# A change to a kernel

A Trainium2 kernel in raw Bass. Each change is traced through the code before it is run; then its result is given, and at the end why.

## The inputs

From the reference program:

~~~python
kernel_name = 'mk_adj_preln_d2_adj_r2_f3b90c'
~~~

The reference program's inputs, by name, type and shape:

~~~text
x: float32 [8192, 128]
adj: float32 [8192, 8192]
L0_gnn_weight: float32 [128, 128]
L0_gnn_att_weight: float32 [4, 64]
L1_gnn_W_msg: float32 [128, 128]
L1_gnn_b_msg: float32 [128]
L1_gnn_W_ih: float32 [384, 128]
L1_gnn_W_hh: float32 [384, 128]
L1_gnn_b_ih: float32 [384]
L1_gnn_b_hh: float32 [384]
~~~

## The kernel

This version passes the check below. Parts that the changes do not touch are left out, as marked.

~~~python
from contextlib import ExitStack
import numpy as np
import concourse.bass as bass
from concourse import mybir
F32 = mybir.dt.float32
BF16 = mybir.dt.bfloat16
I32 = mybir.dt.int32
ALU = mybir.AluOpType
ACT = mybir.ActivationFunctionType
AX = mybir.AxisListType
P = 128
N, D = 8192, 128
# ... lines 13 to 15 left out
G = 4
NG = T // G
# ... lines 18 to 22 left out
IBITS = 10
WORDS = 592
HALF = WORDS // 2
LAST = N - (BITS - 1) * WORDS
CUT = (0, BITS // 2 * WORDS, N)
PIECE = CUT[1]
SEG = [(0, HALF // 2), (HALF // 2, HALF)]
CAND = 4 * 8
LEVELS = 3
K = 16
KR = K - 2
NEI0 = (127 + IBITS) * WORDS
W_DMAS = 4
A_DMAS = 2 * H
B_DMAS = 7
XC = 16
HN = N // 2
E2 = 10
# ... lines 41 to 47 stand in the diff
def gat_gru_kernel(nc, x, adj, weight, att, W_msg, b_msg, W_ih, W_hh, b_ih, b_hh, out):
    ctx = ExitStack()
    with ctx:
        def sb(name, shape, dt=F32):
            return ctx.enter_context(nc.sbuf_tensor(name, shape, dt))
        def sem(name):
            return ctx.enter_context(nc.semaphore(name))
        wh_table = nc.dram_tensor("wh_table", [N, TW], F32, kind="Internal").ap()
        g_table = nc.dram_tensor("g_table", [N, D], F32, kind="Internal").ap()
        adj_values = adj.rearrange("i (j o) -> (i j) o", o=1)
# ... lines 58 to 64 left out
        idx2 = sb("idx2", [P, NG, E2], I32)
        val2 = sb("val2", [P, NG, E2])
        edge_row2 = sb("edge_row2", [P, NG, E2])
# ... lines 68 to 71 left out
        ones_f = sb("ones_f", [P, P])
        shift = sb("shift", [P, P])
        wrap = sb("wrap", [P, P])
        pid_low = sb("pid_low", [P, 1])
        ones1 = sb("ones1", [P, 1])
        pid = sb("pid", [P, 1])
# ... lines 78 to 80 left out
        tri = sb("tri", [P, P])
# ... lines 82 to 91 left out
        adj_in = sb("adj_in", [P, SLOTS, PIECE])
# ... lines 93 to 97 left out
        nbr = sb("nbr", [P, G, K])
        first2 = sb("first2", [P, G, 2])
        send = sb("send", [P, G, K])
# ... lines 101 to 109 left out
        logit_c = scr[:, 0:G * K * H].rearrange("p (g k h) -> p g k h", g=G, k=K)
        recv = sb("recv", [P, G, K])
# ... lines 112 to 115 left out
        checks = sb("checks", [P, 5, NG])
        over = sb("over", [P, 14])
        unsure = sb("unsure", [P, NG, E2])
        late = sb("late", [P, G, K])
        count = sb("count", [P, 3, G])
        total = sb("total", [P, G])
        spill = sb("spill", [P, 2, G])
        base2 = sb("base2", [P, 2, G + 1])
        off2 = sb("off2", [P, 2, 2, G])
        valid2 = sb("valid2", [P, 2, G + 1])
        send2 = sb("send2", [P, G, C2])
        dsend = sb("dsend", [P, G, C2])
        dsend_over = sb("dsend_over", [P, G - 1, C2])
        after_off = sb("after_off", [P, 2, 2 * G, P])
        place2 = sb("place2", [P, 2, G + 1])
        edge_j2 = sb("edge_j2", [P, E2])
        row_f2 = sb("row_f2", [P, E2])
        row_i2 = sb("row_i2", [P, E2], I32)
        val_idx2 = sb("val_idx2", [P, 2, E2], I32)
        over1 = sb("over1", [P, 1])
        empty = sb("empty", [P, 2 * T])
        over_f = sb("over_f", [1, 1])
        over_i = sb("over_i", [1, 1], I32)
        valid = sb("valid", [P, 2, G, K])
# ... lines 140 to 142 left out
        ownT = sb("ownT", [P, 2, G, P])
# ... lines 144 to 146 left out
        pen = sb("pen", [P, G, K])
# ... lines 148 to 168 left out
        sel2 = st0[:].rearrange("p t s -> p (t s)")[:, 0:E2 * K].rearrange("p (e k) -> p e k", e=E2)
        picked2 = st0[:].rearrange("p t s -> p (t s)")[:, E2 * K:2 * E2 * K].rearrange("p (e k) -> p e k", e=E2)
# ... lines 171 to 194 left out
        late_arena2 = after_off[:].rearrange("p h k r -> p (h k r)")
# ... lines 196 to 226 left out
        gen_u = adj_in[:, 3, 9 * P:10 * P]
        gen_out = adj_in[:, 3, 10 * P:11 * P]
        gen_cols = adj_in[:, 3, 11 * P:19 * P].rearrange("p (k i) -> p k i", k=2 * H)
        ps = ctx.enter_context(nc.psum_tensor("ps", [P, 8, 512], F32))
        ps_small = ps[:, 4, :]
        ps_off = ps_small[:, 0:G]
        ps_recv = ps_small[:, 16:16 + G * K].rearrange("p (g k) -> p g k", g=G)
        ps_pm = ps_small[:, 96:96 + G * 2 * H].rearrange("p (g k) -> p g k", g=G)
        ps_c = ps_small[:, 160:160 + G * KR * (H + 1)].rearrange("p (g k c) -> p g k c", g=G, k=KR)
# ... lines 236 to 248 stand in the diff
        w_in = sem("w_in")
        adj_sem = [sem(f"adj_in{i}") for i in range(SLOTS)]
        iota_done = sem("iota_done")
        const_done = sem("const_done")
        var_done = sem("var_done")
        sd_done = sem("sd_done")
        ln0_done = sem("ln0_done")
        wtr_done = sem("wtr_done")
        wtr_out = sem("wtr_out")
# ... lines 258 to 261 left out
        table_rows = sem("table_rows")
# ... lines 263 to 265 left out
        whbar_done = sem("whbar_done")
# ... lines 267 to 279 left out
        off2_mm = sem("off2_mm")
# ... lines 281 to 368 left out
        def unit(q, h):
            return q if h and q < PRE else (PRE + q if q < PRE else 2 * q + 1 - h)
        def group_of(n):
            return n if n < PRE else (n - PRE if n < 2 * PRE else n // 2)
        def turn_bank(q):
            return 4 if q in (4, 9) else 7
        def schedule(eng, body):
            for s in range(NG):
                do = "".join(k for n, k in enumerate("ctbg") if 0 <= s - n < NG)
                body(s, s % 2, do)
        with nc.Block() as block:
# ... lines 380 to 392 left out
            def _(pool):
# ... lines 394 to 416 left out
                def values(s):
                    pool.wait_ge(idx2_done, s + 1)
                    for k in range(E2):
# ... lines 420 to 424 left out
                def early_rows(q):
                    n = unit(q, 1)
                    for k in range(5):
                        nc.gpsimd.indirect_dma_start(
                            out=edges_in[:, n % RING2, k, :], out_offset=None, in_=g_table[0:HN, :],
                            in_offset=bass.IndirectOffsetOnAxis(ap=idx2[:, q, 5 + k:6 + k], axis=0),
                        ).then_inc(edges_landed[n % RING2], 16)
                for q in range(NG):
                    pool.wait_ge(table_rows, q + 1)
                    pool.dma_start(wh_rows[:, tiles(q * G), :], t_bufs[q % TBUFS]).then_inc(table_out[q % TBUFS], 16)
                for n in range(TBUFS):
                    pool.wait_ge(table_out[n], 16 * ((NG - 1 - n) // TBUFS + 1))
                rows(0)
                for s in range(1, NG - 1):
                    values(s - 1)
                    rows(s)
# ... lines 441 to 453 stand in the diff
                act.dma_start(wx[:, 0:D], weight).then_inc(w_in, 16)
                act.dma_start(w_raw[:, 0, :], W_msg).then_inc(w_in, 16)
                act.dma_start(w_raw[:, 1:4, :], W_ih.rearrange("(c p) d -> p c d", p=P)).then_inc(w_in, 16)
                act.dma_start(w_raw[:, 4:7, :], W_hh.rearrange("(c p) d -> p c d", p=P)).then_inc(w_in, 16)
                for c in range(1, T // XC, 2):
                    act.dma_start(x1[:, c * XC:(c + 1) * XC, :], x_rows[:, c * XC:(c + 1) * XC, :]).then_inc(x_in[c], 16)
                def deviation0(c):
                    act.wait_ge(var_done, c + 1)
                    nc.scalar.activation(sd0[:, c * XC:(c + 1) * XC], var0[:, c * XC:(c + 1) * XC], ACT.Sqrt, bias=epsc[:, 0:1]) \
# ... lines 463 to 469 left out
                def indicate(s, t, half):
# ... lines 471 to 476 left out
                    nc.scalar.activation(ind[:, t % 2, a:b], adj_in[:, slot, 0:b - a].bitcast(I32), ACT.Relu, bias=1.0, scale=-1.0,
                                         accum_out=empty[:, bass.ds(tile * 2 + half, 1)]).then_inc(ind_done, 1)
# ... lines 479 to 485 left out
                def h2_columns(s):
                    act.wait_ge(h2tr_mm, s + 1)
                    nc.scalar.copy(hT[:, 0], ps_tr).then_inc(h2T_done, 1)
                def message_out(s, par):
                    act.wait_ge(g_mm, s + 1)
                    if not isinstance(s, int) or s >= 2:
                        act.wait_ge(g_out[par], (s - par) * 8)
                    nc.scalar.copy(g_buf[:, par, :, 0:D], ps_tr).then_inc(g_copied, 1)
                    act.wait_ge(g_copied, s + 1)
                    act.dma_start(g_rows[:, tiles(s * G), :], g_buf[:, par, :, 0:D]).then_inc(g_out[par], 16)
                def spread(s):
                    act.wait_ge(pm_done, s + 1)
                    nc.scalar.copy(pm3[:, :, 0, :], pm[:])
                    nc.scalar.copy(pm3[:, :, 1, :], pm[:])
                    act.wait_ge(pm_mm, s + 1)
                    nc.scalar.copy(pm3[:, :, 2, :], ps_pm).then_inc(pm3_done, 1)
# ... lines 502 to 504 left out
                def exps(s):
                    act.wait_ge(lg_done, s + 1)
                    nc.scalar.activation(ex[:], lg[:], ACT.Exp).then_inc(ex_done, 1)
# ... lines 508 to 510 left out
                def normed(q):
                    if q >= 2:
                        act.wait_ge(turned2, q - 1)
                    for t in range(G):
                        ins = nc.scalar.activation(h2r[:, q % 2, t, :], x1[:, q * G + t, :], ACT.Relu,
                                                   bias=nmr1[:, q * G + t:q * G + t + 1], scale=rs1[:, q * G + t:q * G + t + 1])
                    ins.then_inc(h2r_done, 1)
# ... lines 518 to 522 left out
                def body(s, par, do):
# ... lines 524 to 546 left out
                    if "g" in do:
                        h2_columns(s - 3)
# ... lines 549 to 552 left out
                    if "g" in do:
                        message_out(s - 3, 1 - par)
                    if "c" in do:
                        scan(3, 0)
                    if "b" in do:
                        spread(s - 2)
                    if "c" in do:
                        scan(3, 1)
                    if "b" in do:
                        exps(s - 2)
                schedule(act, body)
                normed(0)
                normed(1)
# ... lines 566 to 591 stand in the diff
                message_out(NG - 1, (NG - 1) % 2)
            @block.tensor
            def _(pe):
                pe.wait_ge(const_done, 2)
                pe.wait_ge(w_in, W_DMAS * 16)
                nc.tensor.transpose(ps[:, 5, 0:P], wx[:, 0:D], ident[:]).then_inc(wtr_done, 1)
                for c in range(7):
                    ins = nc.tensor.transpose(ps[:, 6 + c // 4, (c % 4) * P:(c % 4 + 1) * P], w_raw[:, c, :], ident[:])
                ins.then_inc(wtr_done, 1)
                pe.wait_ge(att_in, A_DMAS * 16)
# ... lines 602 to 611 left out
                def project(q):
                    pe.wait_ge(hT_done, q + 1)
                    if q >= 1:
                        pe.wait_ge(table_rows, q)
# ... lines 616 to 619 left out
                def mean_row():
                    pe.wait_ge(hbar_done, 1)
                    pe.wait_ge(table_rows, NG)
# ... lines 623 to 650 left out
                def rest_logits(s, par, busy):
                    pe.wait_ge(crest_done, s + 1)
                    if busy:
                        pe.wait_ge(recv_done, s + 2)
                    for t in range(G):
                        ins = nc.tensor.matmul(ps_c[:, t].rearrange("p k c -> p (k c)"), ownT[:, par, t, :],
                                               cm_rest[:, t].rearrange("p k c -> p (k c)"), start=True, stop=True)
                    ins.then_inc(c_mm, 1)
                def list_places(s, busy):
# ... lines 660 to 662 left out
                    nc.tensor.matmul(ps_off, tri[:], rest[:], start=True, stop=True).then_inc(off_done, 1)
                def maxima(s, par):
                    pe.wait_ge(pm_done, s + 1)
                    for t in range(G):
                        ins = nc.tensor.matmul(ps_pm[:, t, :], own[:, par, t, :], pm[:, t, :], start=True, stop=True)
                    ins.then_inc(pm_mm, 1)
# ... lines 669 to 673 left out
                def aggregate(s, par):
                    pe.wait_ge(weighted, s + 1)
                    for t in range(G):
                        o = ps[:, 5 + t // 2, (t % 2) * TW:(t % 2 + 1) * TW]
                        nc.tensor.matmul(o, ident[:], rows_in[:, par, t, 0, :], start=True, stop=False)
                        nc.tensor.matmul(o, ident[:], rows_in[:, par, t, 1, :], start=False, stop=False)
                        ins = nc.tensor.matmul(o, ownT[:, par, t, :], rows_in[:, par, t, 2, :], start=False, stop=True)
                    ins.then_inc(agg_mm, 1)
                def message_columns(s):
                    pe.wait_ge(h2_done, s + 1)
                    if not isinstance(s, int) or s >= 1:
                        pe.wait_ge(g_copied, s)
                    for t in range(G):
                        ins = nc.tensor.transpose(ps_tr[:, t, :], h2[:, t, :], ident[:])
                    ins.then_inc(h2tr_mm, 1)
                def message_rows(s):
                    pe.wait_ge(h2T_done, s + 1)
                    for t in range(G):
                        ins = nc.tensor.matmul(ps_tr[:, t, :], hT[:, 0, t, :], wT[:, 0, :], start=True, stop=True)
# ... lines 693 to 722 stand in the diff
                    if "g" in do:
                        aggregate(s - 3, 1 - par)
                    if "c" in do:
                        pack(s, 0)
                    if "b" in do:
                        send_lists2(s - 2)
                    if "t" in do:
                        list_places(s - 1, "g" in do)
                    if "c" in do:
# ... lines 732 to 736 left out
                    if "g" in do:
                        message_rows(s - 3)
                    if "c" in do:
                        pack(s, 2)
                    if "b" in do:
                        rest_logits(s - 2, par, "t" in do)
                    if "t" in do:
                        places2(s - 1)
                    if "b" in do:
                        maxima(s - 2, par)
                    if "t" in do:
                        neighbours2(s - 1)
                    if "c" in do:
                        pack(s, 3)
                def turn2(q):
                    pe.wait_ge(h2r_done, q + 1)
                    if q == 0:
                        pe.wait_ge(seg_done, T)
                    if q >= 2:
                        pe.wait_ge(cols2_done, q - 1)
                    for t in range(G):
# ... lines 758 to 786 stand in the diff
                pe.wait_ge(over_done, 1)
                nc.tensor.transpose(ps[0:1, 3, 0:P], over1[:], ident[:]).then_inc(over_mm, 1)
            @block.vector
            def _(dve):
                V = nc.vector
                steps = [0]
                def link(ins):
                    steps[0] += 1
                    ins.then_inc(dve_step, 1)
                    dve.wait_ge(dve_step, steps[0])
# ... lines 797 to 815 left out
                V.tensor_copy(pid[:], pid_i[:])
# ... lines 817 to 821 left out
                for t in range(G):
                    V.tensor_scalar(iota1[:, t * P:(t + 1) * P], iota[:], float(t * P + 1), None, ALU.add)
                V.memset(ones_f[:], 1.0)
                V.memset(count[:], 0.0)
                V.memset(base2[:], -float(P))
                V.tensor_scalar(pid_low[:], pid[:], -float(P), None, ALU.add)
                V.tensor_scalar(pid1[:], pid[:], 1.0, None, ALU.add)
                V.tensor_scalar(ident[:], iota[:], pid[:, 0:1], None, ALU.is_equal)
                link(V.tensor_scalar(tri[:], iota[:], pid[:, 0:1], None, ALU.is_gt))
                V.tensor_scalar(shift[:], iota[:], pid1[:, 0:1], None, ALU.is_equal)
                V.tensor_scalar(wrap[:], iota1[:, 0:P], pid_low[:, 0:1], 2.0, ALU.subtract, ALU.is_equal)
                for b in range(BITS):
                    V.tensor_scalar(bit_w[:, b, :], ident[:], -float(1 << (b + IBITS)), None, ALU.mult)
                for t in range(G):
                    V.tensor_copy(send[:, t, K - 1:K], pid1[:])
                    ins = V.tensor_scalar(send2[:, t, C2 - 1:C2], pid1[:], float(t * P), None, ALU.add)
# ... lines 838 to 843 left out
                def variance0(c):
# ... lines 845 to 850 left out
                    V.tensor_tensor(half, st[:, :, 1], st[:, :, 4], ALU.subtract)
# ... lines 852 to 867 left out
                def table(q):
# ... lines 869 to 874 left out
                    V.tensor_copy(t_bufs[q % TBUFS].rearrange("p (b t) c -> p b t c", b=2), v[:, :, :, 0:TW]) \
                        .then_inc(table_rows, 1)
                def mean_row():
                    dve.wait_ge(hT_done, NG)
                    link(V.tensor_reduce(hbar[:], hsum[:], AX.X, ALU.add))
# ... lines 880 to 896 left out
                def woven(m):
# ... lines 898 to 908 left out
                    if m == 15:
                        dve.wait_ge(whbar_mm, 1)
                        V.tensor_copy(whbar[:], ps[:, 5, 0:D]).then_inc(whbar_done, 1)
# ... lines 912 to 918 left out
                def decode(s):
                    dve.wait_ge(seg_done, s * G + G)
                    link(V.tensor_scalar(cand_i[:], cand[:], 0.0, None, ALU.max))
                    V.tensor_scalar(word_i[:], cand_i[:], (1 << IBITS) - 1, None, ALU.bitwise_and)
                    link(V.tensor_scalar(bits_i[:], cand_i[:], ((1 << BITS) - 1) << IBITS, None, ALU.bitwise_and))
                    link(V.tensor_copy(bits[:], bits_i[:]))
                    for n in range(LEVELS):
                        V.tensor_scalar(top[:].bitcast(I32), bits[:].bitcast(I32), 0x7F800000, None, ALU.bitwise_and)
                        link(V.tensor_scalar(expo[:], bits[:].bitcast(I32), 23, None, ALU.logical_shift_right))
                        V.scalar_tensor_tensor(out=taken[:, :, n * CAND:(n + 1) * CAND], in0=expo[:], scalar=float(WORDS),
                                               in1=word_i[:], op0=ALU.mult, op1=ALU.add)
                        link(V.tensor_tensor(bits[:], bits[:], top[:], ALU.subtract))
                    V.tensor_reduce(checks[:, 0, bass.ds(s, 1)], bits[:].rearrange("p g c -> p (g c)"), AX.X, ALU.max)
                    link(V.tensor_reduce(checks[:, 1, bass.ds(s, 1)], cand[:].rearrange("p g (s e) -> p (g s) e", e=8)[:, :, 7],
                                         AX.X, ALU.max))
                def list_neighbours(s, par):
# ... lines 935 to 943 left out
                    V.tensor_scalar(valid[:, par], nbr[:], float(NEI0), None, ALU.is_ge)
                    V.tensor_scalar(send[:, :, 0:KR], nbr[:, :, 2:K], float(NEI0), 0.0, ALU.subtract, ALU.max)
                    link(V.tensor_scalar(first2[:], nbr[:, :, 0:2], float(NEI0), None, ALU.subtract))
                    V.tensor_reduce(checks[:, 2, bass.ds(s, 1)], nbr[:, :, K - 1], AX.X, ALU.max)
                    V.tensor_reduce(rest[:], valid[:, par, :, 2:K], AX.X, ALU.add).then_inc(rest_done, 1)
                def list_edges(s, par):
# ... lines 950 to 952 left out
                    V.tensor_reduce(checks[:, 3, bass.ds(s, 1)], list_end[:], AX.X, ALU.max)
# ... lines 954 to 956 left out
                    for t in range(G):
                        ins = V.scalar_tensor_tensor(out=own[:, par, t, :], in0=iota[:], scalar=list_end[:, t:t + 1],
                                                     in1=below[:, t, :], op0=ALU.is_lt, op1=ALU.subtract)
                    ins.then_inc(own_done, 1)
                def edge_indices(s, par):
                    dve.wait_ge(recv_done, s + 1)
                    V.tensor_scalar(valid3[:, par, :, 2], recv[:, :, K - 1], 0.0, None, ALU.is_gt)
                    V.tensor_copy(valid3[:, par, :, 0:2], valid[:, par, :, 0:2])
                    link(V.tensor_scalar(place[:], recv[:, :, KR], -1.0, pid[:, 0:1], ALU.mult, ALU.add))
                    link(V.tensor_tensor(sel[:, par], iota[:, 0:KR].unsqueeze(1).to_broadcast([P, G, KR]),
                                         place[:].unsqueeze(2).to_broadcast([P, G, KR]), ALU.is_equal))
                    link(V.tensor_tensor(picked[:], sel[:, par], recv[:, :, 0:KR], ALU.mult))
                    V.tensor_copy(idx[:, :, 0:2], first2[:])
                    link(V.tensor_reduce(edge_j[:], picked[:], AX.X, ALU.add))
                    V.scalar_tensor_tensor(out=idx[:, :, 2], in0=valid3[:, par, :, 2], scalar=-1.0, in1=edge_j[:], op0=ALU.add, op1=ALU.add) \
                        .then_inc(idx_done, 1)
                    for t in range(G):
                        ins = V.tensor_scalar(ownT[:, par, t, :], iota1[:, 0:P], recv[:, t, K - 1:K], None, ALU.is_equal)
                    link(ins)
                def child_logits(s, par):
                    dve.wait_ge(gathered[par], (s - par) * (3 * G * 8) + 3 * G * 16)
                    mask = valid3[:, par]
                    V.tensor_tensor(cm[:, :, :, 0:H], rows_in[:, par, :, :, D:TW],
                                    mask.unsqueeze(3).to_broadcast([P, G, 3, H]), ALU.mult)
                    link(V.tensor_copy(cm[:, :, :, H], mask))
                    V.tensor_tensor(cm_rest[:], sel[:, par].unsqueeze(3).to_broadcast([P, G, KR, H + 1]),
                                    cm[:, :, 2, :].unsqueeze(2).to_broadcast([P, G, KR, H + 1]), ALU.mult) \
                        .then_inc(crest_done, 1)
                def row_maximum(s, par):
                    dve.wait_ge(c_mm, s + 1)
                    V.tensor_scalar(pen[:, :, 0:2], valid3[:, par, :, 0:2], -1.0, BIG, ALU.add, ALU.mult)
                    link(V.tensor_scalar(pen[:, :, 2:K], ps_c[:, :, :, H], -1.0, BIG, ALU.add, ALU.mult))
                    V.tensor_tensor(logit_c[:, :, 0:2, :], cm[:, :, 0:2, 0:H],
                                    pen[:, :, 0:2].unsqueeze(3).to_broadcast([P, G, 2, H]), ALU.add)
                    link(V.tensor_tensor(logit_c[:, :, 2:K, :], ps_c[:, :, :, 0:H],
                                         pen[:, :, 2:K].unsqueeze(3).to_broadcast([P, G, KR, H]), ALU.add))
                    V.tensor_copy(pm[:, :, 0:H], parent[:, tiles(s * G), :])
                    link(V.tensor_reduce(cmax[:], logit_c[:].rearrange("p g k h -> p g h k"), AX.X, ALU.max))
                    link(V.tensor_tensor(smax[:], cmax[:], pm[:, :, 0:H], ALU.add))
                    V.scalar_tensor_tensor(out=pm[:, :, H:2 * H], in0=smax[:], scalar=ALPHA, in1=smax[:],
                                           op0=ALU.mult, op1=ALU.max).then_inc(pm_done, 1)
                def edge_logits(s, par):
                    dve.wait_ge(pm3_done, s + 1)
                    lgv = lg[:].rearrange("p (g k) h -> p g k h", g=G)
                    link(V.tensor_tensor(lgv, rows_in[:, par, :, :, D:TW], pm3[:, :, :, 0:H], ALU.add))
                    link(V.scalar_tensor_tensor(out=lg2[:], in0=lg[:], scalar=ALPHA, in1=lg[:], op0=ALU.mult, op1=ALU.max))
                    link(V.tensor_tensor(lgv, lg2[:].rearrange("p (g k) h -> p g k h", g=G), pm3[:, :, :, H:2 * H], ALU.subtract))
                    V.tensor_scalar(lg[:], lg[:], 0.0, None, ALU.min).then_inc(lg_done, 1)
                def weigh(s, par):
                    dve.wait_ge(ex_done, s + 1)
                    r = rows_in[:, par].rearrange("p g k c -> p (g k) c")
                    link(V.tensor_tensor(r[:, :, D:TW], ex[:],
                                         valid3[:, par].rearrange("p g k -> p (g k)").unsqueeze(2).to_broadcast([P, 3 * G, H]), ALU.mult))
                    rf = r[:, :, 0:D].rearrange("p e (h f) -> p e h f", h=H)
                    V.tensor_tensor(rf, rf, r[:, :, D:TW].unsqueeze(3).to_broadcast([P, 3 * G, H, F]), ALU.mult) \
                        .then_inc(weighted, 1)
# ... lines 1013 to 1036 left out
                    link(V.reciprocal(rs1[:, tiles(s * G)], sd[:]))
                    V.scalar_tensor_tensor(out=nmr1[:, tiles(s * G)], in0=mv[:, :, 0], scalar=-1.0, in1=rs1[:, tiles(s * G)], op0=ALU.mult, op1=ALU.mult) \
                        .then_inc(ln2_done, 1)
                def halves(a):
                    return a.rearrange("p (h g) -> p h g", h=2)
                def count2(s, par):
                    link(V.tensor_scalar(late[:], nbr[:], float(NEI0 + HN), None, ALU.is_ge))
                    V.tensor_reduce(total[:], valid[:, par], AX.X, ALU.add)
                    link(V.tensor_reduce(count[:, 1, :], late[:], AX.X, ALU.add))
                    V.tensor_tensor(count[:, 2, :], total[:], count[:, 1, :], ALU.subtract).then_inc(counted2, 1)
# ... lines 1047 to 1055 stand in the diff
                    V.tensor_scalar(valid2[:, :, G], base2[:, :, G], pid_low[:, 0:1], None, ALU.is_gt)
                    V.tensor_reduce(checks[:, 4, s:s + 1], base2[:, :, G], AX.X, ALU.max)
                    V.scalar_tensor_tensor(out=off2[:, :, 1, :], in0=off2[:, :, 0, :], scalar=float(P), in1=base2[:, :, 0:G], op0=ALU.max, op1=ALU.add)
                    V.tensor_tensor(send2[:, :, K + 2:K + 4].rearrange("p g h -> p h g"), send2[:, :, K:K + 2].rearrange("p g h -> p h g"),
                                    base2[:, :, 0:G], ALU.add).then_inc(send2_done, 1)
                def differences2(s):
# ... lines 1062 to 1082 stand in the diff
                    V.tensor_copy(idx2[:, s, :], edge_j2[:])
                    link(V.tensor_scalar(row_i2[:], row_f2[:], -1.0, None, ALU.add))
                    link(V.tensor_scalar(row_i2[:], row_i2[:], int(np.log2(N)), None, ALU.logical_shift_left))
                    if s >= 2:
                        dve.wait_ge(values_in[s % 2], 16 * E2 * (s // 2))
                    V.tensor_tensor(val_idx2[:, s % 2, :], row_i2[:], idx2[:, s, :], ALU.bitwise_or).then_inc(idx2_done, 1)
                    V.memset(unsure[:, s, :], 0.0).then_inc(list2_read, 1)
                def body(s, par, do):
                    early = isinstance(s, int) and s < 2
                    if "g" in do:
                        weigh(s - 3, 1 - par)
# ... lines 1094 to 1112 left out
                    if "t" in do:
                        list_edges(s - 1, 1 - par)
                        count2(s - 1, 1 - par)
                    if "c" in do:
                        search(s, 1)
                    if "b" in do:
                        child_logits(s - 2, par)
                    if early:
                        woven(s * 2 * G + 4)
                        woven(s * 2 * G + 5)
                    if "t" in do:
                        edge_indices(s - 1, 1 - par)
                        offsets2(s - 1)
                    if "b" in do:
                        row_maximum(s - 2, par)
                    if "t" in do:
                        differences2(s - 1)
                    if "c" in do:
                        search(s, 2)
                    if early:
                        woven(s * 2 * G + 6)
                        woven(s * 2 * G + 7)
                    if "b" in do:
                        edge_logits(s - 2, par)
# ... lines 1137 to 1177 stand in the diff
                link(V.tensor_reduce(over_f[:], ps[0:1, 3, 0:P], AX.X, ALU.max))
                link(V.tensor_copy(over_i[:], over_f[:]))
                restart()
        with nc.Block() as block:
            @block.sync
            def _(sp):
                general = sp.value_load(over_i[0:1, 0:1], min_val=0, max_val=1)
                with sp.If(general > 0):
                    sp.wait_ge(gen_bias_clear, 1)
# ... lines 1187 to 1210 left out
            def _(pool):
# ... lines 1212 to 1214 left out
                with pool.Else():
# ... lines 1216 to 1227 left out
                    for q in range(NG):
                        if q >= PRE:
# ... lines 1230 to 1232 left out
            def _(dve):
                V = nc.vector
                steps = [0]
                def link(ins):
                    steps[0] += 1
                    ins.then_inc(dve_step, 1)
                    dve.wait_ge(dve_step, steps[0])
# ... lines 1240 to 1247 left out
                with dve.If(general > 0):
# ... lines 1249 to 1256 left out
                    link(V.tensor_tensor(b_part[:], b_all[:], b_hi[:], ALU.subtract))
                    link(V.tensor_copy(b_lo[:], b_part[:]))
                    link(V.tensor_copy(b_rows[32:64, :], b_lo[32:64, :]))
                    link(V.tensor_tensor(b_part[:], b_part[:], b_lo[:], ALU.subtract))
# ... lines 1261 to 1264 left out
                    with dve.Fori(0, T) as i:
# ... lines 1266 to 1270 left out
                        with dve.Fori(0, T) as b:
                            stage(b)
                            dve.wait_ge(turned, i * (2 * T) + b + 1)
                            link(V.tensor_scalar(gen_mask, ps[:, 0, 0:P], 0.0, None, ALU.is_gt))
# ... lines 1275 to 1280 left out
                        V.memset(over[:], 0.0).then_inc(max_step, 1)
                        dve.wait_ge(max_mm, i + 1)
                        link(V.tensor_reduce(cmax[:, 0, :], ps[:, 1, :].rearrange("p (h j) -> p h j", h=H), AX.X, ALU.max))
# ... lines 1284 to 1288 left out
                        V.memset(over[:], 0.0).then_inc(cols_done, 1)
# ... lines 1290 to 1293 left out
                        with dve.Fori(0, T) as b:
                            stage(b)
                            dve.wait_ge(turned, i * (2 * T) + b + (T + 1))
                            link(V.tensor_scalar(gen_mask, ps[:, 0, 0:P], 0.0, None, ALU.is_gt))
# ... lines 1298 to 1301 left out
                            link(V.tensor_tensor(gen_lg, gen_lg, gen_pm[:, H:2 * H, :], ALU.subtract))
# ... lines 1303 to 1324 left out
                    with dve.Fori(0, T) as i:
# ... lines 1326 to 1336 left out
                        link(V.memset(over[:], 0.0))
                        V.memset(over[:], 0.0).then_inc(gen_sum, 1)
# ... lines 1339 to 1343 left out
                        link(V.tensor_tensor(gen_u, gen_h, gen_n, ALU.subtract))
# ... lines 1345 to 1353 left out
                with dve.Else():
                    def prepare(q):
                        if q >= 2:
                            dve.wait_ge(agg2_mm, q - 1)
                        for h in (1, 0):
                            w = own2[:, q % 2, h]
                            for t in range(G):
                                k = 5 * h + t
                                V.tensor_scalar(w[:, t, :], iota1[:, t * P:(t + 1) * P], edge_row2[:, q, k:k + 1], val2[:, q, k:k + 1],
                                                ALU.is_equal, ALU.mult)
                            k = 5 * h + G
                            ins = V.tensor_scalar(w[:, G:2 * G, :].rearrange("p k r -> p (k r)"), iota1[:], edge_row2[:, q, k:k + 1],
# ... lines 1366 to 1382 left out
                    def mix(q):
                        dve.wait_ge(n_done, q + 1)
                        V.tensor_tensor(dT, h2T[:, q, :], nT, ALU.subtract).then_inc(diff_done, 1)
# ... lines 1386 to 1403 left out
            def _(act):
# ... lines 1405 to 1436 left out
                with act.Else():
                    def normed(q):
                        act.wait_ge(turned2, q - 1)
                        for t in range(G):
                            ins = nc.scalar.activation(h2r[:, q % 2, t, :], x1[:, q * G + t, :], ACT.Relu,
                                                       bias=nmr1[:, q * G + t:q * G + t + 1], scale=rs1[:, q * G + t:q * G + t + 1])
                        ins.then_inc(h2r_done, 1)
# ... lines 1444 to 1451 left out
                    def body(q):
# ... lines 1453 to 1466 left out
                        if NF < q + 5 < NG:
                            normed(q + 5)
# ... lines 1469 to 1471 left out
                    normed(NF)
# ... lines 1473 to 1604 left out
~~~

## The check

Each version is built for the chip and then run in the instruction-level simulator with its race detector on. The run must end, and the outputs must be finite and agree with the reference within bounds. A version can fail by a data race, a semaphore race, a deadlock, NaN or inf, wrong values, a read of memory that it has not written, or a refusal by the build. The simulator fills memory that was never written with NaN and refuses most reads of bytes that still belong to an earlier tile.

## Change 1, to the kernel above

~~~diff
--- before.py
+++ after.py
@@ -41,7 +41,7 @@
 C2 = K + 5
 TBUFS = 6
 RING2 = 17
-PRE = 5
+PRE = 3
 NF = 6
 TW = D + H
 assert WORDS <= 1 << IBITS and BITS + IBITS <= 24 and WORDS == 2 * HALF and 0 < LAST <= WORDS
@@ -236,13 +236,19 @@
         ps_tr = ps[:, 7, :].rearrange("p (g d) -> p g d", g=G)
         R0 = 2 * (TW + H)
         O0 = R0 + E2 * C2
-        ps_list2 = ps[:, 5, R0:R0 + E2 * C2].rearrange("p (e c) -> p e c", e=E2)
-        ps_main2 = ps[:, 5, R0 + K:R0 + K + 2 * (5 * C2 + 1)].rearrange("p (h y) -> p h y", h=2)[:, :, 0:G * C2] \
-            .rearrange("p h (k c) -> p h k c", k=G)[:, :, :, 0]
-        ps_off2 = ps[:, 5, O0:O0 + 2 * G]
-        ps_tot2 = ps[:, 5, O0 + 2 * G:O0 + 4 * G]
-        ps_shift = ps[:, 6, R0:R0 + G * C2]
-        ps_wrap = ps[:, 6, R0 + G * C2:R0 + (2 * G - 1) * C2]
+        def ps_list2(s):
+            return ps[:, 1 if s >= NG - 2 else 5, R0:R0 + E2 * C2].rearrange("p (e c) -> p e c", e=E2)
+        def ps_main2(s):
+            return ps[:, 1 if s >= NG - 2 else 5, R0 + K:R0 + K + 2 * (5 * C2 + 1)].rearrange("p (h y) -> p h y", h=2)[:, :, 0:G * C2] \
+                .rearrange("p h (k c) -> p h k c", k=G)[:, :, :, 0]
+        def ps_off2(s):
+            return ps[:, 0 if s == NG - 1 else 5, O0:O0 + 2 * G]
+        def ps_tot2(s):
+            return ps[:, 0 if s == NG - 1 else 5, O0 + 2 * G:O0 + 4 * G]
+        def ps_shift(s):
+            return ps[:, 0 if s == NG - 1 else 6, R0:R0 + G * C2]
+        def ps_wrap(s):
+            return ps[:, 0 if s == NG - 1 else 6, R0 + G * C2:R0 + (2 * G - 1) * C2]
         x_in = [sem(f"x_in{i}") for i in range(T // XC)]
         b_in = sem("b_in")
         att_in = sem("att_in")
@@ -441,13 +447,12 @@
                 for par in range(2):
                     pool.wait_ge(g_out[par], 16 * (NG // 4))
                 pool.wait_ge(ind_done, 2 * T - 3)
-                for q in range(2):
-                    early_rows(q)
+                early_rows(0)
                 rows(NG - 1)
                 values(NG - 2)
-                early_rows(2)
+                early_rows(1)
                 values(NG - 1)
-                for q in range(3, PRE):
+                for q in range(2, PRE):
                     early_rows(q)
             @block.scalar
             def _(act):
@@ -566,26 +571,26 @@
                 columns(0)
                 columns(1)
                 received(NG - 1)
+                spread(NG - 2)
+                exps(NG - 2)
                 deviation(NG - 3)
                 h2_rows(NG - 3)
                 h2_columns(NG - 3)
-                spread(NG - 2)
                 message_out(NG - 3, (NG - 3) % 2)
-                exps(NG - 2)
                 normed(2)
                 normed(3)
                 columns(2)
                 columns(3)
+                normed(4)
+                normed(5)
                 deviation(NG - 2)
                 h2_rows(NG - 2)
-                h2_columns(NG - 2)
-                message_out(NG - 2, (NG - 2) % 2)
                 spread(NG - 1)
                 exps(NG - 1)
-                normed(4)
-                normed(5)
+                h2_columns(NG - 2)
                 columns(4)
                 columns(5)
+                message_out(NG - 2, (NG - 2) % 2)
                 deviation(NG - 1)
                 h2_rows(NG - 1)
                 h2_columns(NG - 1)
@@ -693,30 +698,31 @@
                     ins.then_inc(g_mm, 1)
                 def places2(s):
                     pe.wait_ge(counted2, s + 1)
-                    if s >= 1:
+                    if s == 0:
+                        pe.wait_ge(table_rows, NG - 1)
+                    elif s < NG - 1:
                         pe.wait_ge(list2_read, s)
-                    else:
-                        pe.wait_ge(table_rows, NG - 1)
                     both = count[:, 1:3, :].rearrange("p h g -> p (h g)")
-                    nc.tensor.matmul(ps_off2, tri[:], both, start=True, stop=True)
-                    nc.tensor.matmul(ps_tot2, ones_f[:], both, start=True, stop=True).then_inc(off2_mm, 1)
+                    nc.tensor.matmul(ps_off2(s), tri[:], both, start=True, stop=True)
+                    nc.tensor.matmul(ps_tot2(s), ones_f[:], both, start=True, stop=True).then_inc(off2_mm, 1)
                 def neighbours2(s):
                     pe.wait_ge(send2_done, s + 1)
-                    nc.tensor.matmul(ps_shift, shift[:], send2[:].rearrange("p g c -> p (g c)"), start=True, stop=True)
-                    nc.tensor.matmul(ps_wrap, wrap[:], send2[:, 0:G - 1, :].rearrange("p g c -> p (g c)"), start=True, stop=True) \
+                    nc.tensor.matmul(ps_shift(s), shift[:], send2[:].rearrange("p g c -> p (g c)"), start=True, stop=True)
+                    nc.tensor.matmul(ps_wrap(s), wrap[:], send2[:, 0:G - 1, :].rearrange("p g c -> p (g c)"), start=True, stop=True) \
                         .then_inc(shift_mm, 1)
                 def send_lists2(s):
                     pe.wait_ge(after_done, s + 1)
                     if s >= 1:
                         pe.wait_ge(list2_read, s)
+                    if s == 0:
+                        pe.wait_ge(whbar_done, 1)
+                    elif s < NG - 2:
                         pe.wait_ge(var2_done, s)
-                    else:
-                        pe.wait_ge(whbar_done, 1)
                     for h in range(2):
                         for t in range(G):
-                            nc.tensor.matmul(ps_list2[:, h * 5 + t, :], after_off[:, h, t, :], dsend[:, t, :], start=True, stop=True)
+                            nc.tensor.matmul(ps_list2(s)[:, h * 5 + t, :], after_off[:, h, t, :], dsend[:, t, :], start=True, stop=True)
                         for t in range(G):
-                            ins = nc.tensor.matmul(ps_list2[:, h * 5 + G, :], after_off[:, h, G + t, :],
+                            ins = nc.tensor.matmul(ps_list2(s)[:, h * 5 + G, :], after_off[:, h, G + t, :],
                                                    dsend_over[:, t - 1, :] if t else dsend[:, 0, :], start=(t == 0), stop=(t == G - 1))
                     ins.then_inc(list2_mm, 1)
                 def body(s, par, do):
@@ -758,29 +764,29 @@
                         ins = nc.tensor.transpose(ps[:, 2 + q % 2, t * D:(t + 1) * D], h2r[:, q % 2, t, :], ident[:])
                     ins.then_inc(turned2, 1)
                 schedule(pe, body)
-                aggregate(NG - 3, (NG - 3) % 2)
                 turn2(0)
                 turn2(1)
                 list_places(NG - 1, True)
                 send_lists(NG - 1, (NG - 1) % 2)
                 rest_logits(NG - 2, (NG - 2) % 2, True)
+                aggregate(NG - 3, (NG - 3) % 2)
+                maxima(NG - 2, (NG - 2) % 2)
+                send_lists2(NG - 2)
                 message_columns(NG - 3)
-                maxima(NG - 2, (NG - 2) % 2)
+                places2(NG - 1)
+                aggregate(NG - 2, (NG - 2) % 2)
                 message_rows(NG - 3)
-                send_lists2(NG - 2)
-                places2(NG - 1)
                 neighbours2(NG - 1)
-                aggregate(NG - 2, (NG - 2) % 2)
                 turn2(2)
                 turn2(3)
+                rest_logits(NG - 1, (NG - 1) % 2, False)
+                send_lists2(NG - 1)
+                maxima(NG - 1, (NG - 1) % 2)
                 message_columns(NG - 2)
-                message_rows(NG - 2)
-                send_lists2(NG - 1)
-                rest_logits(NG - 1, (NG - 1) % 2, False)
-                maxima(NG - 1, (NG - 1) % 2)
-                aggregate(NG - 1, (NG - 1) % 2)
                 turn2(4)
                 turn2(5)
+                aggregate(NG - 1, (NG - 1) % 2)
+                message_rows(NG - 2)
                 message_columns(NG - 1)
                 message_rows(NG - 1)
                 pe.wait_ge(cols2_done, NF)
@@ -1047,9 +1053,9 @@
                     V.tensor_scalar(send2[:, :, 0:K], nbr[:], float(NEI0), 0.0, ALU.subtract, ALU.max)
                 def offsets2(s):
                     dve.wait_ge(off2_mm, s + 1)
-                    V.tensor_copy(off2[:, :, 0, :], halves(ps_off2))
-                    V.tensor_scalar(valid2[:, :, 0:G], halves(ps_tot2), pid[:, 0:1], None, ALU.is_gt)
-                    link(V.tensor_scalar(spill[:], halves(ps_tot2), -float(P), 0.0, ALU.add, ALU.max))
+                    V.tensor_copy(off2[:, :, 0, :], halves(ps_off2(s)))
+                    V.tensor_scalar(valid2[:, :, 0:G], halves(ps_tot2(s)), pid[:, 0:1], None, ALU.is_gt)
+                    link(V.tensor_scalar(spill[:], halves(ps_tot2(s)), -float(P), 0.0, ALU.add, ALU.max))
                     V.tensor_tensor(send2[:, :, K:K + 2].rearrange("p g h -> p h g"), off2[:, :, 0, :], count[:, 0:2, :], ALU.subtract)
                     for n in range(G):
                         link(V.tensor_tensor(base2[:, :, n + 1], base2[:, :, n], spill[:, :, n], ALU.add))
@@ -1062,21 +1068,21 @@
                     dve.wait_ge(shift_mm, s + 1)
                     if s >= 1:
                         dve.wait_ge(list2_mm, s)
-                    link(V.tensor_tensor(dsend[:], send2[:], ps_shift.rearrange("p (g c) -> p g c", g=G), ALU.subtract))
-                    V.tensor_tensor(dsend_over[:], dsend[:, 1:G, :], ps_wrap.rearrange("p (g c) -> p g c", g=G - 1), ALU.subtract)
+                    link(V.tensor_tensor(dsend[:], send2[:], ps_shift(s).rearrange("p (g c) -> p g c", g=G), ALU.subtract))
+                    V.tensor_tensor(dsend_over[:], dsend[:, 1:G, :], ps_wrap(s).rearrange("p (g c) -> p g c", g=G - 1), ALU.subtract)
                     for h in range(2):
                         ins = V.tensor_tensor(after_off[:, h], iota[:].unsqueeze(1).to_broadcast([P, 2 * G, P]),
                                               off2[:, h].rearrange("p k g -> p (k g)").unsqueeze(2).to_broadcast([P, 2 * G, P]), ALU.is_ge)
                     ins.then_inc(after_done, 1)
                 def edges2(s):
                     dve.wait_ge(list2_mm, s + 1)
-                    V.tensor_scalar(place2[:, :, 0:G], ps_main2, -1.0, pid[:, 0:1], ALU.mult, ALU.add)
+                    V.tensor_scalar(place2[:, :, 0:G], ps_main2(s), -1.0, pid[:, 0:1], ALU.mult, ALU.add)
                     for h in range(2):
-                        V.tensor_scalar(place2[:, h, G:G + 1], ps_list2[:, h * 5 + G, K + 2 + h:K + 3 + h], -1.0, pid[:, 0:1], ALU.mult, ALU.add)
-                    link(V.tensor_tensor(edge_row2[:, s, :], ps_list2[:, :, C2 - 1], valid2[:].rearrange("p h k -> p (h k)"), ALU.mult))
+                        V.tensor_scalar(place2[:, h, G:G + 1], ps_list2(s)[:, h * 5 + G, K + 2 + h:K + 3 + h], -1.0, pid[:, 0:1], ALU.mult, ALU.add)
+                    link(V.tensor_tensor(edge_row2[:, s, :], ps_list2(s)[:, :, C2 - 1], valid2[:].rearrange("p h k -> p (h k)"), ALU.mult))
                     link(V.tensor_tensor(sel2, iota[:, 0:K].unsqueeze(1).to_broadcast([P, E2, K]),
                                          place2[:].rearrange("p h k -> p (h k)").unsqueeze(2).to_broadcast([P, E2, K]), ALU.is_equal))
-                    link(V.tensor_tensor(picked2, sel2, ps_list2[:, :, 0:K], ALU.mult))
+                    link(V.tensor_tensor(picked2, sel2, ps_list2(s)[:, :, 0:K], ALU.mult))
                     V.scalar_tensor_tensor(out=row_f2[:], in0=valid2[:].rearrange("p h k -> p (h k)"), scalar=float(s * G * P),
                                            in1=edge_row2[:, s, :], op0=ALU.mult, op1=ALU.add)
                     link(V.tensor_reduce(edge_j2[:], picked2, AX.X, ALU.add))
@@ -1137,41 +1143,41 @@
                     if steps[0]:
                         restart()
                 schedule(dve, body)
-                weigh(NG - 3, (NG - 3) % 2)
                 search(NG - 1, 3)
                 decode(NG - 1)
                 list_neighbours(NG - 1, (NG - 1) % 2)
                 child_logits(NG - 2, (NG - 2) % 2)
                 list_edges(NG - 1, (NG - 1) % 2)
+                weigh(NG - 3, (NG - 3) % 2)
+                edge_indices(NG - 1, (NG - 1) % 2)
+                row_maximum(NG - 2, (NG - 2) % 2)
                 add_first(NG - 3)
-                edge_indices(NG - 1, (NG - 1) % 2)
+                edge_logits(NG - 2, (NG - 2) % 2)
                 finish_norm(NG - 3)
-                row_maximum(NG - 2, (NG - 2) % 2)
+                weigh(NG - 2, (NG - 2) % 2)
+                count2(NG - 1, (NG - 1) % 2)
                 edges2(NG - 2)
-                count2(NG - 1, (NG - 1) % 2)
-                edge_logits(NG - 2, (NG - 2) % 2)
                 offsets2(NG - 1)
+                child_logits(NG - 1, (NG - 1) % 2)
                 differences2(NG - 1)
-                weigh(NG - 2, (NG - 2) % 2)
                 add_first(NG - 2)
+                row_maximum(NG - 1, (NG - 1) % 2)
                 finish_norm(NG - 2)
-                child_logits(NG - 1, (NG - 1) % 2)
-                row_maximum(NG - 1, (NG - 1) % 2)
                 edges2(NG - 1)
                 edge_logits(NG - 1, (NG - 1) % 2)
                 weigh(NG - 1, (NG - 1) % 2)
+                V.tensor_reduce(over[:, 5:6], empty[:], AX.X, ALU.max)
+                link(V.tensor_reduce(over[:, 0:5], checks[:], AX.X, ALU.max))
+                for n, bound in enumerate((0.5, float(1 << IBITS), float(NEI0), P + 0.5, 0.5, PIECE + 0.5)):
+                    V.tensor_scalar(over[:, 7 + n:8 + n], over[:, n:n + 1], bound, None, ALU.is_ge)
+                link(V.tensor_scalar(unsure[:], edge_row2[:], 0.5, None, ALU.is_ge))
                 add_first(NG - 1)
                 finish_norm(NG - 1)
                 for par in range(2):
                     dve.wait_ge(values_in[par], 16 * E2 * (NG // 2))
-                link(V.tensor_scalar(unsure[:], edge_row2[:], 0.5, None, ALU.is_ge))
                 link(V.tensor_tensor(val2[:], val2[:], unsure[:], ALU.mult))
                 link(V.scalar_tensor_tensor(out=unsure[:], in0=val2[:], scalar=0.0, in1=unsure[:], op0=ALU.is_gt, op1=ALU.subtract))
-                V.tensor_reduce(over[:, 6:7], unsure[:].rearrange("p q e -> p (q e)"), AX.X, ALU.min)
-                V.tensor_reduce(over[:, 5:6], empty[:], AX.X, ALU.max)
-                link(V.tensor_reduce(over[:, 0:5], checks[:], AX.X, ALU.max))
-                for n, bound in enumerate((0.5, float(1 << IBITS), float(NEI0), P + 0.5, 0.5, PIECE + 0.5)):
-                    V.tensor_scalar(over[:, 7 + n:8 + n], over[:, n:n + 1], bound, None, ALU.is_ge)
+                link(V.tensor_reduce(over[:, 6:7], unsure[:].rearrange("p q e -> p (q e)"), AX.X, ALU.min))
                 link(V.tensor_scalar(over[:, 13:14], over[:, 6:7], -0.5, None, ALU.is_le))
                 V.tensor_reduce(over1[:], over[:, 7:14], AX.X, ALU.max).then_inc(over_done, 1)
                 dve.wait_ge(over_mm, 1)
~~~

### Trace

1. Hunks in the diff's order.
 - `PRE = 5` becomes 3: unit numbering and the number of early units.
 - `ps_list2`, `ps_main2`, `ps_off2`, `ps_tot2`, `ps_shift` and `ps_wrap` become functions of s. Lists go to bank 1 for s >= NG-2; offsets, shift and wrap go to bank 0 for s == NG-1.
 - Pool tail: `early_rows(0)`, rows, values, `early_rows(1)`, values, `early_rows(2)`.
 - ACT tail: `spread`/`exps(NG-2)` move ahead of `deviation(NG-3)`; `normed(4)`, `normed(5)` and `message_out(NG-2)` move.
 - PE helpers: `places2` drops `list2_read` at NG-1; `send_lists2` drops `var2_done` from NG-2 on.
 - PE tail: `aggregate(NG-3)` moves from first to after `rest_logits(NG-2)`; other steps are reordered.
 - DVE helpers: the bank functions are called.
 - DVE tail: `weigh(NG-3)` moves after `list_edges(NG-1)`; `add_first(NG-3)` moves after `edge_indices(NG-1)` and `row_maximum(NG-2)`; the checks are split.

2. Sizes. `after_off` and the iota tiling use G = 4 and P = 128; N = 8192 gives 64 tiles, so NG = 16 and NG-1 = 15. With H = 4, `ps_c` ends at 160 + 4·14·5 = 440. TW = 132, R0 = 272, the list takes 210 columns, O0 = 482 and the totals end at 498, within 512. `ps_wrap` ends at 272 + 84 + 63 = 419, so bank 0 holds shift, wrap and offsets without overlap.

3. Are banks 0 and 1 free when first rewritten? `turn2(0)` carries `pe.wait_ge(seg_done, T)`, and it precedes `send_lists2(14)` and `places2(15)` on the PE. DVE has then finished every scan segment, while turn2 itself writes banks 2 and 3. The Trainium skill's PSUM page says any two engines on one bank and quadrant at once collide. For the scan banks, the `seg_done` wait separates them.

4. Dropped `list2_read` in `places2(15)`. It protected bank 5 from a PE write during `edges2(14)` reads. Now `places2(15)` writes bank 0 and `edges2(14)` reads bank 1. `count` is written by `count2(15)` after `places2(14)` was consumed by `offsets2(14)`. Closed by the new banks.

5. Dropped `var2_done` in `send_lists2(14)`. It kept list writes in bank 5 away from `add_first` reads of aggregate results. The list is in bank 1 for 14 and 15, and `send_lists2(15)` still has `list2_read` >= 15, signalled at the end of `edges2(14)`. Closed.

6. Does the tail cycle? DVE: `search(15,3)` to `list_edges(15)`, then `weigh(13)`, which needs `ex_done` 14 from the scheduled body. `edge_indices(15)` needs `recv_done` 16. PE reaches `send_lists(15)` after `turn2(0)`, `turn2(1)` and `list_places(15)`, all fed by DVE steps already issued. `rest_logits(14)` needs `crest_done` 15 and `recv_done` 16, then `aggregate(13)` needs `weighted` 14. `row_maximum(14)` gets `c_mm` 15; `maxima(14)` gets `pm_done` 15; `spread(14)` gets `pm_mm` 15; `add_first(13)` is fed by `aggregate(13)`; `edge_logits(14)` gets `pm3_done` 15. ACT's `deviation(13)` then follows `exps(14)`, fed by that. No cycle shows in the printed waits.

7. Buffers of parity 1 (13 % 2 = 1 and 15 % 2 = 1). `valid3[:, 1]` is read by `weigh(13)` and rewritten by `edge_indices(15)`; both are on DVE with weigh first, and weigh's read of it is in a `link`, which waits for it. `sel[:, 1]` is read by `child_logits(13)`, long past. `ownT = sb("ownT", [P, 2, G, P])` has two slots, so tile groups 13 and 15 share slot 1.

8. Who reads `ownT[:, 1]` of group 13? `rest_logits(13)`, past, and `aggregate(13)`: `nc.tensor.matmul(o, ownT[:, par, t, :], rows_in[:, par, t, 2, :], start=False, stop=True)`. Who writes it next? `edge_indices(15)`: `V.tensor_scalar(ownT[:, par, t, :], iota1[:, 0:P], recv[:, t, K - 1:K], None, ALU.is_equal)`. Question: does anything put aggregate(13) before that write?

9. In the loop, trip s = 10: PE issues `aggregate(7)` at the g step, then `list_places(9)` and later the send of group 9, and `edge_indices(9)` waits `recv_done` 10, which follows that send. The TensorE page says matmuls start and complete in program order, so aggregate(7) has finished. The old tail kept this: `aggregate(NG-3)` stood first on PE, and DVE's `add_first(13)` stood before `edge_indices(15)`.

10. In the new tail, PE runs `send_lists(15)`, `rest_logits(14)`, `aggregate(13)`. `rest_logits(14)` with busy True waits `recv_done` >= 16, so aggregate(13) starts only after the very signal that releases `edge_indices(15)`. DVE runs `weigh(13)`, then `edge_indices(15)`, whose only printed wait is `dve.wait_ge(recv_done, s + 1)`; the function is printed whole. `add_first(13)`, which consumes the aggregate, comes two steps later.

11. Could an unseen line order them? aggregate(13) needs `weighted` 14, raised by the last instruction of `weigh(13)`, directly before `edge_indices(15)` on DVE. Any DVE wait for aggregate(13) would have to lie inside `edge_indices`, and none does. ACT's `received(15)` cannot wait for it either, because aggregate(13) stands behind `recv_done` 16 on PE; such a wait would be a cycle. In the other direction, aggregate(13) waits only for `weighted` 14, not for the end of `edge_indices(15)`. PE reading and DVE writing slot 1 are therefore unordered. If DVE gets ahead, group 13 is aggregated with group 15's ownership matrix.

12. Remaining places, briefly. `cm_rest` for 15 is written after `c_mm` 15 was seen; `pm` for 15 after `pm3_done` 15. `aggregate(14)` follows `add_first(13)` on banks 5 and 6 through `weighted` 15. The body of `rows`, the ring waits for PRE = 3 and `add_first` are left out.

13. Weighing. The `ownT` slot-1 overlap holds on every schedule, since no wait chain joins the two accesses; the bank moves close and no deadlock shows before it. The race detector should report a write by DVE against a PE read of `ownT`. The forecast is a data race.

Verdict before the run: it fails with a data race (chance of passing: 4 in 100).

### Result

The version failed with a data race.

~~~text
RaceCondition: Single-core race (core 0)
WRITE(ownT) without proper synchronization with prior op READ(ownT) which is PE instruction #2809, but this WRITE is only synchronized with PE instructions through #2802.
Prior Instruction I-5680 :  PE Matmult out=[dt.float32@ps_set+2560:[[4096, 128], [1, 132]]] in=[dt.float32@rows_in_set+1848:[[3168, 128], [1, 132]], dt.float32@ownT_set+512:[[1024, 128], [1, 128]]] start_tensor_calc=False stop_tensor_calc=True tile_size=(128, 128) tile_position=(0, 0) 
Current Instruction I-9499 : DVE TensorScalarPtr out=[dt.float32@ownT_set+512:[[1024, 128], [1, 128]]] in=[dt.float32@iota1_set:[[512, 128], [1, 128]], dt.float32@recv_set+15:[[64, 128], [1, 1]]] op0=AluOpType.is_equal reverse0=False op1=AluOpType.bypass reverse1=False apply_transpose=False is_tensor_scalar_addr=False is_scalar_tensor_tensor=False is_tensor_tensor_scan=False negate_second_output=False 
~~~

## Trying a fix

Steps 8 to 11 found this. READ `#2809` is group 13's first `ownT` matmul in `aggregate(NG - 3)`; WRITE `I-9499` is `edge_indices(NG - 1)`, synchronized only through `#2802`. Offset 512 is slot 1. Placing the aggregate before `send_lists(NG - 1)` puts it behind `recv_done`.

~~~diff
--- before.py
+++ after.py
@@ -768,7 +768,7 @@
                 turn2(1)
                 list_places(NG - 1, True)
+                aggregate(NG - 3, (NG - 3) % 2)
                 send_lists(NG - 1, (NG - 1) % 2)
                 rest_logits(NG - 2, (NG - 2) % 2, True)
-                aggregate(NG - 3, (NG - 3) % 2)
                 maxima(NG - 2, (NG - 2) % 2)
                 send_lists2(NG - 2)
~~~

The matmuls of group 13 now precede the send whose result raises `recv_done` 16, so every write of `edge_indices(NG - 1)` follows them. `list_places(NG - 1)` stays ahead, so `list_edges` and then `weigh(NG - 3)` can supply `weighted` 14 without a cycle. No count changes. A hidden second fault remains possible in the left-out bodies of `add_first` or `rows`, or in scratch shared across the reordered DVE steps. Chance of passing: 77 in 100.

The patched version passed the check.

The pass confirms that the order of `aggregate(13)` and `edge_indices(15)` was the fault; the patched version was not run on a chip. The patch cures it. The try's "puts it behind `recv_done`" has the direction reversed: the aggregate now stands ahead of the send, and it is the write that comes behind `recv_done` 16. That the group 15 send precedes `recv_done` 16 rests on the left-out bodies of `send_lists` and `received`. Given up: that send now waits, through `weighted` 14, for `weigh(13)`. The other reordered steps and bank moves were not tested one by one.

## Why change 1 failed

The deciding rule comes from the message and the skill: a write must be ordered behind an earlier read of the same bytes on another engine, and engines meet only through semaphores. The passing kernel put `aggregate(13)` ahead of group 15's send on PE, and `add_first(13)` ahead of `edge_indices(15)` on DVE.

On a chip the overwrite is possible too: the Trainium skill's overview calls unsynced concurrent access a real hazard.

The trace in hindsight. Steps 8 to 10 decided it: the slot shared by 13 and 15, and `recv_done` 16 releasing both sides. The first result settles step 11's doubt: nothing unseen ordered the pair.

Step 6 is false at "all fed by DVE steps already issued": `turn2` waits for `h2r_done`, which ACT raises in `normed(0)` and `normed(1)`. No cycle follows from that. Step 10's "only printed wait" passes over the `link` calls in `edge_indices`, which wait on DVE's own `dve_step` and order nothing on PE.

Step 2 took H = 4 from outside the printed code; the message's 132 columns, less D = 128, confirm it, and 440, 482, 498 and 419 recount. Steps 3, 5 and 9 rested partly on left-out lines: the scan banks, `add_first` and the loop place of `send_lists`. The bank moves and the dropped waits of steps 4 and 5 stay in the patched version, which passed.

To carry over. When a consumer such as `aggregate` is moved later on one engine, or a wait that stood ahead of the rewrite is moved behind it, check that another engine's next rewrite of each operand, here two groups on, is still ordered, by its own wait or by a chain of waits, after something signalled by that consumer or behind it. A count that the consumer, or a step ahead of it in its engine's queue, waits for proves no such order.
